# A change to a kernel

A Trainium2 kernel in raw Bass. Each change is traced through the code before it is run; then its result is given, and at the end why.

## The inputs

From the reference program:

~~~python
kernel_name = 'mk_perceiver_d1_seqx_r4_97f606'
~~~

The reference program's inputs, by name, type and shape:

~~~text
x: float32 [1, 128, 256]
ctx_1024: float32 [1, 12544, 256]
L0_xattn_Wq: float32 [256, 256]
L0_xattn_bq: float32 [256]
L0_xattn_Wk: float32 [256, 256]
L0_xattn_bk: float32 [256]
L0_xattn_Wv: float32 [256, 256]
L0_xattn_bv: float32 [256]
L0_xattn_Wo: float32 [256, 256]
L0_xattn_bo: float32 [256]
L0_attn_in_proj_w: float32 [1024, 256]
L0_attn_in_proj_b: float32 [1024]
L0_attn_conv_w: float32 [512, 1, 4]
L0_attn_conv_b: float32 [512]
L0_attn_dt_w: float32 [512, 512]
L0_attn_dt_b: float32 [512]
L0_attn_b_w: float32 [512, 512]
L0_attn_c_w: float32 [512, 512]
L0_attn_A_log: float32 [512]
L0_attn_D_param: float32 [512]
L0_attn_out_w: float32 [256, 512]
L0_attn_out_b: float32 [256]
L0_ffn_W_exp: float32 [256, 1024]
L0_ffn_b_exp: float32 [1024]
L0_ffn_up_weights: float32 [10, 512, 2, 2]
L0_ffn_up_bias: float32 [1024]
L0_ffn_down_weights: float32 [10, 512, 2, 2]
L0_ffn_W_con: float32 [1024, 256]
L0_ffn_b_con: float32 [256]
L0_ffn_down_bias: float32 [256]
~~~

## The kernel

This version passes the check below. Parts that the changes do not touch are left out, as marked.

~~~python
from contextlib import ExitStack
import concourse.bass as bass
from concourse import mybir
F32 = mybir.dt.float32
F32R = mybir.dt.float32r
ALU = mybir.AluOpType
ACT = mybir.ActivationFunctionType
AX_X = mybir.AxisListType.X
P = 128
D = 256
DC = D // P
NQ = 128
NK = 12544
H = 16
DH = D // H
TK = 128
CT = 2
CK = TK * CT
NCH = NK // CK
GP = 4
VW = 32
STACK = 3
K_COPIES = 2 * GP
ONE_ROW = 32 * STACK
INNER = 512
IC = INNER // P
TAPS = 4
HID = 1024
HC = HID // P
STAGES = 10
LN_EPS = 1e-5
SUM_LIMIT = 1e30
WARM = (12, 20, 8, 10, 2)
assert NCH * CK == NK and NCH % 2 == 1 and H * DH == D and 4 * 32 == P
def perceiver_block(nc: bass.Bass, A):
    with ExitStack() as ctx:
        def sb(name, shape, dt=F32):
            return ctx.enter_context(nc.sbuf_tensor(name, shape, dt))
        def pb(name, shape, dt=F32):
            return ctx.enter_context(nc.psum_tensor(name, shape, dt))
        def sem(name):
            return ctx.enter_context(nc.semaphore(name))
        ident = sb("ident", [P, P])
        side = sb("side", [P, 2])
        x_tok = sb("x_tok", [P, D])
# ... lines 46 to 52 left out
        wv = sb("wv", [P, DC, D])
# ... lines 54 to 56 left out
        wv_hi = sb("wv_hi", [P, DC, D], F32R)
        wv_lo = sb("wv_lo", [P, DC, D], F32R)
# ... lines 59 to 63 left out
        q_hi = sb("q_hi", [P, 2, 2, NQ], F32R)
        q_lo = sb("q_lo", [P, 2, 2, NQ], F32R)
        q_stack = sb("q_stack", [P, 2, GP, 2, NQ], F32R)
# ... lines 67 to 69 left out
        k_hi = [sb(f"k_hi{i}", [P, 2, CK], F32R) for i in range(2)]
# ... lines 71 to 73 left out
        mx = sb("mx", [P, H])
# ... lines 75 to 81 left out
        ok = sb("ok", [P, H])
# ... lines 83 to 115 left out
        down_y = [sb(f"down_y{i}", [P, HID]) for i in range(2)]
        prod = [sb(f"prod{i}", [P, HID]) for i in range(2)]
        stage_w = [sb(f"stage_w{i}", [P, 2, HID]) for i in range(2)]
        e_con = [t[:, :, :, :].rearrange("p t h c -> p (t h c)").rearrange("p (m d) -> p m d", d=D) for t in v_sb]
# ... lines 120 to 123 left out
        acc = pb("acc", [P, 4, NQ])
        scores = [pb(f"scores{i}", [P, 2 * 512]) for i in range(2)]
        k_ps = [pb(f"k_ps{i}", [P, 2, CK]) for i in range(2)]
        v_ps = pb("v_ps", [P, CT, D])
        mixer_w_in = sem("mixer_w_in")
        x_in, consts_in, wq_in, wk_in, wv_in, wo_in, mixer_in, ffn_in = (sem(n) for n in (
            "x_in", "consts_in", "wq_in", "wk_in", "wv_in", "wo_in", "mixer_in", "ffn_in"))
        raw_in = [sem("raw_in0"), sem("raw_in1")]
        stacked = [sem("stacked0"), sem("stacked1")]
        wk_split, wv_split = sem("wk_split"), sem("wv_split")
        split_hi, split = sem("split_hi"), sem("split")
        k_done, v_done = sem("k_done"), sem("v_done")
        k_hi_done, k_lo_done = sem("k_hi_done"), sem("k_lo_done")
        v_ready = sem("v_ready")
        scored, exped, weighed = sem("scored"), sem("exped"), sem("weighed")
        pool_const = sem("pool_const")
        xn_ready, xn_turned, xn_T_ready = sem("xn_ready"), sem("xn_turned"), sem("xn_T_ready")
        var_ready, std_ready = sem("var_ready"), sem("std_ready")
        q_done, q_ready, q_stacked = sem("q_done"), sem("q_ready"), sem("q_stacked")
        max_scored, max_read, max_turned, shift_ready, shift_in = (sem(n) for n in (
            "max_scored", "max_read", "max_turned", "shift_ready", "shift_in"))
        acc_copied, acc_turned, attn_ready, attn_turned, attn_T_ready, wo_done, x1_ready = (sem(n) for n in (
            "acc_copied", "acc_turned", "attn_ready", "attn_turned", "attn_T_ready", "wo_done", "x1_ready"))
        in_done_x, in_done_z, halved, conv_ready, conv_tanhed, z_tanhed, u_ready = (sem(n) for n in (
            "in_done_x", "in_done_z", "halved", "conv_ready", "conv_tanhed", "z_tanhed", "u_ready"))
        dt_done, b_done, c_done, dt_abs, dt_log, dt_arg, decay_ready, b_ready, c_ready, neg_a_ready = (
            sem(n) for n in ("dt_done", "b_done", "c_done", "dt_abs", "dt_log", "dt_arg", "decay_ready",
                             "b_ready", "c_ready", "neg_a_ready"))
        y_ready, out_proj_done, h_done, h_ready, gelu_ready, con_done, y_out_ready, out_written = (
            sem(n) for n in ("y_ready", "out_proj_done", "h_done", "h_ready", "gelu_ready", "con_done",
                             "y_out_ready", "out_written"))
        stage_in = [sem("stage_in0"), sem("stage_in1")]
        ok_ready, ok_turned, ok_known = sem("ok_ready"), sem("ok_turned"), sem("ok_known")
        (g_raw, g_hi, g_split, g_k, g_k_hi, g_k_copied, g_k_lo, g_scored, g_read, g_v, g_v_ready, g_exped,
         g_weighed, g_turned, g_shift, g_shift_in, g_zeroed, g_acc_copied, g_acc_turned, g_attn,
         g_attn_turned, g_attn_T, g_wo_done, g_maxed) = (sem("g_" + n) for n in (
             "raw", "hi", "split", "k", "k_hi", "k_copied", "k_lo", "scored", "read", "v", "v_ready", "exped",
             "weighed", "turned", "shift", "shift_in", "zeroed", "acc_copied", "acc_turned", "attn",
             "attn_turned", "attn_T", "wo_done", "maxed"))
        g_step = sem("g_step")
# ... lines 164 to 166 left out
        butterflies_done = sem("butterflies_done")
        e_turned, e_copied = sem("e_turned"), sem("e_copied")
        dve_step, act_step = sem("dve_step"), sem("act_step")
        def row_on_all(name):
            return A[name].partition_broadcast(P)
        def per_channel(tile, n, width):
            return tile[:, 0:n].unsqueeze(2).broadcast_to([P, n, width])
        block = ctx.enter_context(nc.Block())
        LAST = NCH - 1
        class Chunk:
            def __init__(self, c, par, nth, number=None):
                self.c, self.par, self.nth, self.number = c, par, nth, number
            def later(self, n):
                return Chunk(self.c + n, (self.par + n) % 2, self.nth + (n + self.par) // 2,
                             None if self.number is None else self.number + n)
            def has(self, n):
                return self.number is None or self.number + n <= LAST
        def peeled(c):
            return Chunk(c, c % 2, c // 2 + 1, c)
        def over_chunks(eng, step):
            step(peeled(0))
            with eng.Fori(0, (NCH - 5) // 2) as n:
                step(Chunk(2 * n + 1, 1, n + 1))
                step(Chunk(2 * n + 2, 0, n + 2))
            for c in range(NCH - 4, NCH):
                step(peeled(c))
        def wait_from(eng, s, value, k, first):
            if k.number is None or k.number >= first:
                eng.wait_ge(s, value)
        def unless_ok(eng, general):
            eng.wait_ge(ok_known, 1)
            good = eng.value_load(ok_flag[0:1, 0:1], min_val=0, max_val=1)
            with eng.If(good == 0):
                general()
            with eng.Else():
                eng.nop()
        @block.sync
        def _(sp):
            def load_context(k):
                wait_from(sp, split, k.c - 1, k, 2)
                sp.dma_start(raw[k.par][:, :, :],
                             A["ctx"][bass.ds(k.c, 1), :, :, :].rearrange("c p k n -> (c p) k n")
                             ).then_inc(raw_in[k.par], 16)
            def copy_k_hi(par, copied):
                for r in range(2):
                    for j in range(GP):
                        sp.dma_start(k_stack[par][32 * r:32 * r + 32, :, j, :].bitcast(F32),
                                     k_hi[par][32 * j:32 * j + 32, :, :].bitcast(F32)).then_inc(copied, 16)
            def load_shift(landed):
                sp.dma_start(q_stack[ONE_ROW:ONE_ROW + 1, :, :, :, :].rearrange("o g j s q -> o (g j s q)")
                             .bitcast(F32), neg_max[:, :].bitcast(F32)).then_inc(landed, 16)
            def stack_k(k):
                sp.wait_ge(k_hi_done, k.c + 1)
                wait_from(sp, scored, 4 * k.c - 4, k, 2)
                copy_k_hi(k.par, stacked[k.par])
            sp.dma_start(x_tok[:, :], A["x"][0]).then_inc(x_in, 16)
            sp.dma_start(ident[:, :], A["ident"]).then_inc(consts_in, 16)
            sp.dma_start(wk[:, :, :], A["wk"]).then_inc(wk_in, 16)
            load_context(peeled(0))
            sp.dma_start(bk[:, :], A["bk"]).then_inc(wk_in, 16)
            sp.dma_start(side[:, :], A["side"]).then_inc(consts_in, 16)
            sp.dma_start(wq[:, :, :], A["wq"]).then_inc(wq_in, 16)
            sp.dma_start(bq[:, :], A["bq"]).then_inc(wq_in, 16)
            load_context(peeled(1))
            sp.dma_start(wv[:, :, :], A["wv"]).then_inc(wv_in, 16)
            for t in range(CT):
                sp.dma_start(bv2[:, t, :], row_on_all("bv")).then_inc(wv_in, 16)
            stack_k(peeled(0))
            sp.wait_ge(q_ready, 4)
            for r, part in enumerate((q_hi, q_lo, q_hi)):
                for j in range(GP):
                    sp.dma_start(q_stack[32 * r:32 * r + 32, :, j, :, :].bitcast(F32),
                                 part[32 * j:32 * j + 32, :, :, :].bitcast(F32)).then_inc(q_stacked, 16)
            load_context(peeled(2))
            load_context(peeled(3))
            stack_k(peeled(1))
            sp.dma_start(wo[:, :, :], A["wo"]).then_inc(wo_in, 16)
            sp.dma_start(bo[:, :], row_on_all("bo")).then_inc(wo_in, 16)
            sp.wait_ge(pool_const, 1)
            sp.wait_ge(shift_ready, 1)
            load_shift(shift_in)
            def load_late():
                for to, name in ((in_w, "in_w"), (conv_w, "conv_w")):
                    sp.dma_start(to[:, :, :], A[name]).then_inc(mixer_in, 16)
                for to, name in ((in_b, "in_b"), (conv_b, "conv_b"), (dt_b, "dt_b"), (a_log, "a_log"),
                                 (d_par, "d_par")):
                    sp.dma_start(to[:, :], A[name]).then_inc(mixer_in, 16)
                for to, name in ((dt_w, "dt_w"), (b_w, "b_w"), (c_w, "c_w"), (out_w, "out_w")):
                    sp.dma_start(to[:, :, :], A[name]).then_inc(mixer_w_in, 16)
                sp.dma_start(out_b[:, :], row_on_all("out_b")).then_inc(mixer_w_in, 16)
                sp.dma_start(up_bias[:, :], A["up_bias"]).then_inc(ffn_in, 16)
                sp.dma_start(out_bias[:, 0, :], row_on_all("b_con")).then_inc(ffn_in, 16)
                sp.dma_start(out_bias[:, 1, :], row_on_all("down_bias")).then_inc(ffn_in, 16)
            def step(k):
                if k.has(4):
                    load_context(k.later(4))
                if k.has(2):
                    stack_k(k.later(2))
                if k.number == LAST - 2:
                    load_late()
            over_chunks(sp, step)
            def general():
                def load(n):
                    sp.dma_start(raw[0][:, :, :],
                                 A["ctx"][bass.ds(n, 1), :, :, :].rearrange("c p k n -> (c p) k n")
                                 ).then_inc(g_raw, 16)
                def sweep(before):
                    load(0)
                    with sp.Fori(0, NCH - 1) as n:
                        sp.wait_ge(g_k_hi, n + (before + 1))
                        copy_k_hi(0, g_k_copied)
                        load(n + 1)
                    sp.wait_ge(g_k_hi, before + NCH)
                    copy_k_hi(0, g_k_copied)
# ... lines 281 to 289 left out
        def _(pe):
            def times_wk(par):
                terms = ((wk_hi, c_hi), (wk_lo, c_hi), (wk_hi, c_lo))
                for g in range(2):
                    n = 0
                    for w, c in terms:
                        for kc in range(DC):
                            last = pe.matmul(k_ps[par][:, g, :], w[:, kc, g * P:(g + 1) * P],
                                             c[par][:, kc, :], start=(n == 0), stop=(n == 5))
                            n += 1
                return last
            def project_k(k):
                pe.wait_ge(split, k.c + 1)
                wait_from(pe, k_lo_done, k.c - 1, k, 2)
                times_wk(k.par).then_inc(k_done, 1)
            def times_wv(par):
                terms = ((c_hi, wv_hi), (c_hi, wv_lo), (c_lo, wv_hi))
                for t in range(CT):
                    n = 0
                    for c, w in terms:
                        for kc in range(DC):
                            last = pe.matmul(v_ps[:, t, :], c[par][:, kc, t * TK:(t + 1) * TK],
                                             w[:, kc, :], start=(n == 0), stop=(n == 5))
                            n += 1
                return last
            def project_v(k):
                pe.wait_ge(split, k.c + 1)
                wait_from(pe, v_ready, k.c, k, 1)
                times_wv(k.par).then_inc(v_done, 1)
            def times_q(par, i):
                t, g = i // 2, i % 2
                for j in range(GP):
                    last = pe.matmul(scores[i % 2][:, j * 2 * NQ:(j + 1) * 2 * NQ],
                                     k_stack[par][:, g, j, t * TK:(t + 1) * TK],
                                     q_stack[:, g, j, :, :], start=True, stop=True)
                return last
            def score(k, i):
                if i == 0:
                    pe.wait_ge(stacked[k.par], 16 * K_COPIES * k.nth)
                    pe.wait_ge(k_lo_done, k.c + 1)
                times_q(k.par, i).then_inc(scored, 1)
            def times_probs(par, i, begin=False):
                t, g = i // 2, i % 2
                for h in range(8):
                    last = pe.matmul(acc[32 * (h % 4):32 * (h % 4) + VW, 2 * g + h // 4, :],
                                     v_sb[par][:, t, 8 * g + h, :], probs[i][:, h, :],
                                     start=(begin and h < 4), stop=False, skip_group_check=True)
                return last
            def weigh(k, i, begin=False):
                times_probs(k.par, i, begin).then_inc(weighed, 1)
            def scores_by_query(b):
                for i in range(4):
                    g, j, s = b // 2, 2 * (b % 2) + i // 2, i % 2
                    last = pe.matmul(scores[b % 2][:, i * CK:(i + 1) * CK], q_stack[0:ONE_ROW, g, j, s, :],
                                     k_stack[0][0:ONE_ROW, g, j, :], start=True, stop=True)
                return last
            def out_attention(copied, turned, ready, a_turned, a_ready, done, between=lambda: None):
                pe.wait_ge(copied, 1)
                for b in range(4):
                    last = pe.transpose(scores[0][:, b * P:(b + 1) * P], acc_sb[:, b, :], ident[:, :])
                last.then_inc(turned, 1)
                pe.wait_ge(ready, 1)
                for kc in range(DC):
                    last = pe.transpose(scores[1][:, kc * NQ:(kc + 1) * NQ], attn[:, kc * P:(kc + 1) * P],
                                        ident[:, :])
                last.then_inc(a_turned, 1)
                between()
                pe.wait_ge(a_ready, 1)
                pe.wait_ge(wo_in, 32)
                for kc in range(DC):
                    last = pe.matmul(v_ps[:, 0, :], attn_T[:, kc, :], wo[:, kc, :],
                                     start=(kc == 0), stop=(kc == DC - 1))
                last.then_inc(done, 1)
            pe.wait_ge(consts_in, 32)
            def keep_warm(n):
                for _ in range(n):
                    pe.matmul(acc[:, :, :].rearrange("p a q -> p (a q)"), wk_hi[:, 0, 0:P],
                              k_stack[0][:, 0, 0:2, :].rearrange("p j n -> p (j n)"), start=True, stop=True)
            def turn_normed(nth, to):
                pe.wait_ge(xn_ready, nth)
                for kc in range(DC):
                    last = pe.transpose(to[:, kc * NQ:(kc + 1) * NQ], xn_tok[:, kc * P:(kc + 1) * P],
                                        ident[:, :])
                last.then_inc(xn_turned, 1)
                pe.wait_ge(xn_T_ready, nth)
            turn_normed(1, scores[0])
            pe.wait_ge(wk_split, 1)
            project_k(peeled(0))
            pe.wait_ge(wq_in, 32)
            for g in range(2):
                for kc in range(DC):
                    last = pe.matmul(scores[1][:, g * NQ:(g + 1) * NQ], wq[:, kc, g * P:(g + 1) * P],
                                     xn_T[:, kc, :], start=(kc == 0), stop=(kc == DC - 1))
            last.then_inc(q_done, 1)
            pe.wait_ge(wv_split, 1)
            project_v(peeled(0))
            project_k(peeled(1))
            pe.wait_ge(q_stacked, 16 * STACK * GP)
            pe.wait_ge(stacked[0], 16 * K_COPIES)
            pe.wait_ge(k_lo_done, 1)
            for b in range(4):
                if b >= 2:
                    pe.wait_ge(max_read, b - 1)
                scores_by_query(b).then_inc(max_scored, 1)
            pe.wait_ge(max_read, 4)
            pe.transpose(acc[0:H, 0, :], mx[:, :], ident[:, :]).then_inc(max_turned, 1)
            pe.wait_ge(shift_in, 16)
            pe.wait_ge(pool_const, 1)
            def step(k):
                if k.has(1):
                    project_v(k.later(1))
                for i in range(4):
                    if k.number != 0 or i >= 2:
                        pe.wait_ge(exped, 4 * k.c + i - 1)
                    score(k, i)
                    if i < 2:
                        if k.number != 0:
                            weigh(k.later(1), i + 2)
                    else:
                        if i == 2:
                            pe.wait_ge(v_ready, k.c + 1)
                        weigh(k, i - 2, begin=(k.number == 0 and i == 2))
                    if i == 1 and k.has(2):
                        project_k(k.later(2))
            over_chunks(pe, step)
            for i in (2, 3):
                pe.wait_ge(exped, 4 * LAST + i + 1)
                weigh(peeled(LAST), i)
            def turn_ok():
                pe.wait_ge(ok_ready, 1)
                pe.transpose(scores[1][0:1, 512:512 + P], ok_row[:, :], ident[:, :]).then_inc(ok_turned, 1)
            out_attention(acc_copied, acc_turned, attn_ready, attn_turned, attn_T_ready, wo_done, turn_ok)
            def general():
                with pe.Fori(0, NCH) as n:
                    pe.wait_ge(g_split, n + 1)
                    times_wk(0).then_inc(g_k, 1)
                    pe.wait_ge(g_k_copied, 16 * K_COPIES * n + 16 * K_COPIES)
                    pe.wait_ge(g_k_lo, n + 1)
                    for b in range(4):
                        if b >= 2:
                            pe.wait_ge(g_read, 4 * n + (b - 1))
                        scores_by_query(b).then_inc(g_scored, 1)
                pe.wait_ge(g_read, 4 * NCH)
                pe.transpose(acc[0:H, 0, :], mx[:, :], ident[:, :]).then_inc(g_turned, 1)
                pe.wait_ge(g_shift_in, 16)
                pe.wait_ge(g_zeroed, 1)
                with pe.Fori(0, NCH) as n:
                    pe.wait_ge(g_split, n + (NCH + 1))
                    times_wk(0).then_inc(g_k, 1)
                    times_wv(0).then_inc(g_v, 1)
                    pe.wait_ge(g_k_copied, 16 * K_COPIES * n + 16 * K_COPIES * (NCH + 1))
                    pe.wait_ge(g_k_lo, n + (NCH + 1))
                    pe.wait_ge(g_v_ready, n + 1)
                    for i in range(4):
                        times_q(0, i).then_inc(g_scored, 1)
                        pe.wait_ge(g_exped, 4 * n + (i + 1))
                        times_probs(0, i).then_inc(g_weighed, 1)
                out_attention(g_acc_copied, g_acc_turned, g_attn, g_attn_turned, g_attn_T, g_wo_done)
            unless_ok(pe, general)
            keep_warm(WARM[0])
            turn_normed(2, scores[1])
            pe.wait_ge(mixer_in, 16 * 7)
            for e in range(2 * IC):
                for kc in range(DC):
                    last = pe.matmul(scores[0][:, e * NQ:(e + 1) * NQ], in_w[:, kc, e * P:(e + 1) * P],
                                     xn_T[:, kc, :], start=(kc == 0), stop=(kc == DC - 1))
                if e == IC - 1:
                    last.then_inc(in_done_x, 1)
            last.then_inc(in_done_z, 1)
            pe.wait_ge(butterflies_done, 1)
            for b in range(4):
                if b >= 2:
                    pe.wait_ge(e_copied, b - 1)
                for i in range(4):
                    m, s = 2 * b + i // 2, i % 2
                    last = pe.transpose(k_ps[b % 2][:, i // 2, s * P:(s + 1) * P],
                                        down_y[s][:, m * P:(m + 1) * P], ident[:, :])
                last.then_inc(e_turned, 1)
            keep_warm(WARM[1])
            pe.wait_ge(mixer_w_in, 16 * 5)
            for w, to, done in ((dt_w, scores[1][:, 0:512], dt_done), (b_w, scores[1][:, 512:1024], b_done),
                                (c_w, v_ps[:, :, :].rearrange("p t n -> p (t n)"), c_done)):
                for kc in range(IC):
                    pe.wait_ge(u_ready, kc // 2 + 1)
                    for e in range(IC):
                        last = pe.matmul(to[:, e * NQ:(e + 1) * NQ], w[:, kc, e * P:(e + 1) * P], u[:, kc, :],
                                         start=(kc == 0 and e == 0), stop=(kc == IC - 1),
                                         skip_group_check=True)
                last.then_inc(done, 1)
            keep_warm(WARM[2])
            for kc in range(IC):
                pe.wait_ge(y_ready, kc // 2 + 1)
                last = pe.matmul(k_ps[0][:, 0, :], y_mix[:, kc, :], out_w[:, kc, :],
                                 start=(kc == 0), stop=(kc == IC - 1))
            last.then_inc(out_proj_done, 1)
            keep_warm(WARM[3])
            turn_normed(3, scores[1])
            for m in range(HC):
# ... lines 488 to 490 left out
                if m % 4 == 3:
                    last.then_inc(h_done, 1)
            pe.wait_ge(e_copied, 4)
            keep_warm(WARM[4])
            for m in range(HC):
# ... lines 496 to 500 left out
        def _(act):
            def round_k(par):
                for g in range(2):
                    last = act.activation(k_hi[par][:, g, :], k_ps[par][:, g, :], ACT.Identity,
                                          bias=bk[:, g:g + 1])
                return last
            def k_high(k):
                act.wait_ge(k_done, k.c + 1)
                wait_from(act, stacked[k.par], 16 * K_COPIES * (k.nth - 1), k, 2)
                round_k(k.par).then_inc(k_hi_done, 1)
            def exp_scores(i):
                return act.activation(probs[i][:, :, :].rearrange("p h q -> p (h q)"), scores[i % 2][:, :],
                                      ACT.Exp, scale=DH ** -0.5)
            def negate_maxima():
                return act.activation(neg_max[:, :], acc[0:H, 0, :], ACT.Copy, scale=-1.0)
            def root(nth):
                act.wait_ge(var_ready, nth)
                act.activation(std[:, :], var[:, :], ACT.Sqrt).then_inc(std_ready, 1)
            root(1)
            act.wait_ge(wk_in, 32)
            k_high(peeled(0))
            k_high(peeled(1))
            act.wait_ge(max_turned, 1)
            negate_maxima().then_inc(shift_ready, 1)
            def step(k):
                for i in range(4):
                    act.wait_ge(scored, 4 * k.c + i + 1)
                    if k.number != 0:
                        act.wait_ge(weighed, 4 * k.c + i - 3)
                    exp_scores(i).then_inc(exped, 1)
                    if i == 1 and k.has(2):
                        k_high(k.later(2))
            over_chunks(act, step)
            act.wait_ge(weighed, 4 * NCH)
            act.activation(acc_sb[:, :, :], acc[:, :, :], ACT.Copy).then_inc(acc_copied, 1)
            def general():
                with act.Fori(0, NCH) as n:
# ... lines 538 to 541 left out
                with act.Fori(0, NCH) as n:
                    act.wait_ge(g_k, n + (NCH + 1))
                    round_k(0).then_inc(g_k_hi, 1)
                    for i in range(4):
                        act.wait_ge(g_scored, 4 * n + (4 * NCH + i + 1))
                        exp_scores(i).then_inc(g_exped, 1)
                act.wait_ge(g_weighed, 4 * NCH)
                act.activation(acc_sb[:, :, :], acc[:, :, :], ACT.Copy).then_inc(g_acc_copied, 1)
            unless_ok(act, general)
            root(2)
            act.wait_ge(mixer_in, 16 * 7)
            act.activation(half_in_b[:, :], in_b[:, IC:2 * IC], ACT.Copy, scale=0.5).then_inc(halved, 1)
            act.activation(half_conv_w[:, :, :], conv_w[:, :, :], ACT.Copy, scale=0.5).then_inc(halved, 1)
            act.activation(half_conv_b[:, :], conv_b[:, :], ACT.Copy, scale=0.5).then_inc(halved, 1)
            act.activation(neg_a[:, :], a_log[:, :], ACT.Exp).then_inc(act_step, 1)
            act.wait_ge(act_step, 1)
            act.activation(neg_a[:, :], neg_a[:, :], ACT.Copy, scale=-1.0).then_inc(neg_a_ready, 1)
            for half in range(2):
                act.wait_ge(conv_ready, half + 1)
                act.activation(c_tanh[:, 2 * half:2 * half + 2, :], conv[:, 2 * half:2 * half + 2, :],
                               ACT.Tanh).then_inc(conv_tanhed, 1)
            act.wait_ge(in_done_z, 1)
            act.wait_ge(halved, 1)
            for e in range(IC):
                last = act.activation(z_tanh[:, e, :], scores[0][:, (IC + e) * NQ:(IC + e + 1) * NQ], ACT.Tanh,
                                      scale=0.5, bias=half_in_b[:, e:e + 1])
            last.then_inc(z_tanhed, 1)
            for b in range(4):
                act.wait_ge(e_turned, b + 1)
                act.activation(e_con[b // 2][:, 2 * (b % 2):2 * (b % 2) + 2, :], k_ps[b % 2][:, :, :],
                               ACT.Copy).then_inc(e_copied, 1)
            act.wait_ge(dt_abs, 1)
            act.activation(dt_e[:, :, :], dt_a[:, :, :], ACT.Exp, scale=-1.0).then_inc(act_step, 1)
            act.wait_ge(act_step, 2)
            act.activation(dt_e[:, :, :], dt_e[:, :, :], ACT.Ln, bias=1.0).then_inc(dt_log, 1)
            act.wait_ge(dt_arg, 1)
            act.activation(decay[:, :, :], dt_x[:, :, :], ACT.Exp).then_inc(decay_ready, 1)
            act.wait_ge(b_done, 1)
            act.activation(b_t[:, :, :].rearrange("p e n -> p (e n)"), scores[1][:, 512:1024],
                           ACT.Tanh).then_inc(b_ready, 1)
            act.wait_ge(c_done, 1)
# ... lines 583 to 590 left out
        def _(dve):
            steps = {dve_step: 0, g_step: 0}
            def chain(ins, step=dve_step):
                steps[step] += 1
                ins.then_inc(step, 1)
                dve.wait_ge(step, steps[step])
            def split_weights(hi, lo, w):
                chain(dve.tensor_copy(hi[:, :, :], w[:, :, :]))
                return dve.tensor_tensor(lo[:, :, :], w[:, :, :], hi[:, :, :], ALU.subtract)
            def high_context(par):
                return dve.tensor_copy(c_hi[par][:, :, :], raw[par][:, :, :])
            def low_context(par):
                return dve.tensor_tensor(c_lo[par][:, :, :], raw[par][:, :, :], c_hi[par][:, :, :],
                                         ALU.subtract)
            def split_context(k):
                dve.wait_ge(raw_in[k.par], 16 * k.nth)
                if k.number is None or k.number >= 2:
                    dve.wait_ge(k_done, k.c - 1)
                    dve.wait_ge(v_done, k.c - 1)
                high_context(k.par).then_inc(split_hi, 1)
                dve.wait_ge(split_hi, k.c + 1)
                low_context(k.par).then_inc(split, 1)
            def rest_of_k(par):
                for g in range(2):
                    for j in range(GP):
                        pair = slice(32 * j, 32 * j + 32)
                        last = dve.scalar_tensor_tensor(
                            out=k_stack[par][64:96, g, j, :], in0=k_ps[par][pair, g, :],
                            scalar=bk[pair, g:g + 1], in1=k_hi[par][pair, g, :],
                            op0=ALU.add, op1=ALU.subtract)
                return last
            def k_low(k):
                dve.wait_ge(k_hi_done, k.c + 1)
                wait_from(dve, scored, 4 * k.c - 4, k, 2)
                rest_of_k(k.par).then_inc(k_lo_done, 1)
            def add_bv(par):
                return dve.tensor_tensor(v_sb[par][:, :, :, 0:DH].rearrange("p t h d -> p (t h) d"),
                                         v_ps[:, :, :].rearrange("p t (h d) -> p (t h) d", d=DH),
                                         bv2[:, :, :].rearrange("p t (h d) -> p (t h) d", d=DH), ALU.add)
            def v_out(k):
                dve.wait_ge(v_done, k.c + 1)
                wait_from(dve, weighed, 4 * k.c - 4, k, 2)
                add_bv(k.par).then_inc(v_ready, 1)
            def chunk_maxima(b, to):
                return dve.tensor_reduce(to[:, 4 * b:4 * b + 4],
                                         scores[b % 2][:, :].rearrange("p (h n) -> p h n", h=4), AX_X, ALU.max)
            def layer_norm(src, nth, ps, between=lambda: None):
                chain(dve.bn_stats(stats[:, :], src[:, :]))
                chain(dve.bn_aggr(mv[:, :], stats[:, :]))
                dve.tensor_scalar(var[:, :], mv[:, 1:2], LN_EPS, None, ALU.add).then_inc(var_ready, 1)
                dve.wait_ge(std_ready, nth)
                chain(dve.reciprocal(rstd[:, :], std[:, :]))
                chain(dve.scalar_tensor_tensor(out=newton[:, :], in0=rstd[:, :], scalar=var[:, 0:1],
                                               in1=rstd[:, :], op0=ALU.mult, op1=ALU.mult))
                chain(dve.tensor_scalar(newton[:, :], newton[:, :], -0.5, 1.5, ALU.mult, ALU.add))
                chain(dve.tensor_tensor(rstd[:, :], rstd[:, :], newton[:, :], ALU.mult))
                dve.tensor_scalar(xn_tok[:, :], src[:, :], mv[:, 0:1], rstd[:, 0:1],
                                  ALU.subtract, ALU.mult).then_inc(xn_ready, 1)
                between()
                dve.wait_ge(xn_turned, nth)
                dve.tensor_copy(xn_T[:, :, :], ps[:, 0:DC * NQ].rearrange("p (k n) -> p k n", k=DC)
                                ).then_inc(xn_T_ready, 1)
            def first_splits():
                dve.wait_ge(wk_in, 32)
                split_weights(wk_hi, wk_lo, wk).then_inc(wk_split, 1)
                split_context(peeled(0))
            dve.wait_ge(x_in, 16)
            layer_norm(x_tok, 1, scores[0], first_splits)
            k_low(peeled(0))
            dve.wait_ge(q_done, 1)
            dve.wait_ge(consts_in, 32)
            dve.wait_ge(wq_in, 32)
            for g in range(2):
                chain(dve.tensor_scalar(q_T[:, g, :], scores[1][:, g * NQ:(g + 1) * NQ], bq[:, g:g + 1],
                                        None, ALU.add))
            for s in range(2):
                dve.tensor_scalar(q_hi[:, :, s, :], q_T[:, :, :], side[:, s:s + 1], None,
                                  ALU.mult).then_inc(q_ready, 1)
            dve.wait_ge(q_ready, 2)
            for s in range(2):
                dve.scalar_tensor_tensor(out=q_lo[:, :, s, :], in0=q_T[:, :, :], scalar=side[:, s:s + 1],
                                         in1=q_hi[:, :, s, :], op0=ALU.mult,
                                         op1=ALU.subtract).then_inc(q_ready, 1)
            dve.wait_ge(wv_in, 48)
            split_weights(wv_hi, wv_lo, wv).then_inc(wv_split, 1)
            split_context(peeled(1))
            k_low(peeled(1))
            v_out(peeled(0))
            for b in range(4):
                dve.wait_ge(max_scored, b + 1)
                chunk_maxima(b, mx).then_inc(max_read, 1)
            split_context(peeled(2))
            def step(k):
                if k.has(1):
                    v_out(k.later(1))
                if k.has(3):
                    split_context(k.later(3))
                if k.has(2):
                    k_low(k.later(2))
            over_chunks(dve, step)
            dve.wait_ge(b_half, 1)
            dve.transpose(up_b_T[:, :], up_b[:, :]).then_inc(b_turned, 1)
            dve.wait_ge(wo_in, 32)
            chain(dve.tensor_tensor(x_bo[:, :], x_tok[:, :], bo[:, :], ALU.add))
            heads = scores[0][:, 0:512].rearrange("p (h c) -> p h c", c=VW)
            def out_attention(turned, ready, a_turned, a_ready, done, step, between=lambda: None):
                dve.wait_ge(turned, 1)
                chain(dve.reciprocal(r_sum[:, :], heads[:, :, DH]), step)
                dve.tensor_tensor(attn[:, :].rearrange("p (h d) -> p h d", d=DH), heads[:, :, 0:DH],
                                  per_channel(r_sum, H, DH), ALU.mult).then_inc(ready, 1)
                between()
                dve.wait_ge(a_turned, 1)
                dve.tensor_copy(attn_T[:, :, :], scores[1][:, 0:DC * NQ].rearrange("p (k n) -> p k n", k=DC)
                                ).then_inc(a_ready, 1)
                dve.wait_ge(done, 1)
                chain(dve.tensor_tensor(x1[:, :], x_bo[:, :], v_ps[:, 0, :], ALU.add), step)
            def check_sums():
                chain(dve.tensor_scalar(ok[:, :], heads[:, :, DH], SUM_LIMIT, None, ALU.is_le))
                dve.tensor_reduce(ok_row[:, :], ok[:, :], AX_X, ALU.min).then_inc(ok_ready, 1)
                dve.wait_ge(ok_turned, 1)
                chain(dve.tensor_reduce(ok_all[:, :], scores[1][0:1, 512:512 + P], AX_X, ALU.min))
                dve.tensor_copy(ok_flag[:, :], ok_all[:, :]).then_inc(ok_known, 1)
            out_attention(acc_turned, attn_ready, attn_turned, attn_T_ready, wo_done, dve_step, check_sums)
            def general():
                def split_next(nth):
                    dve.wait_ge(g_raw, 16 * nth)
                    high_context(0).then_inc(g_hi, 1)
                    dve.wait_ge(g_hi, nth)
                    low_context(0).then_inc(g_split, 1)
                with dve.Fori(0, NCH) as n:
                    split_next(n + 1)
                    dve.wait_ge(g_k_hi, n + 1)
                    rest_of_k(0).then_inc(g_k_lo, 1)
                    for b in range(4):
                        dve.wait_ge(g_scored, 4 * n + (b + 1))
                        chunk_maxima(b, ok).then_inc(g_maxed, 1)
                        dve.wait_ge(g_maxed, 4 * n + (b + 1))
                        dve.tensor_tensor(mx[:, 4 * b:4 * b + 4], mx[:, 4 * b:4 * b + 4],
                                          ok[:, 4 * b:4 * b + 4], ALU.max).then_inc(g_read, 1)
                dve.wait_ge(g_shift, 1)
                dve.memset(acc[:, :, :], 0.0).then_inc(g_zeroed, 1)
# ... lines 732 to 741 left out
            dve.wait_ge(mixer_in, 16 * 7)
            dve.wait_ge(pool_const, 1)
            dve.wait_ge(halved, 3)
            dve.wait_ge(in_done_x, 1)
# ... lines 746 to 764 left out
            for half, es in enumerate(halves):
                dve.wait_ge(conv_tanhed, half + 1)
                dve.scalar_tensor_tensor(out=u[:, es, :], in0=c_tanh[:, es, :], scalar=1.0,
                                         in1=conv[:, es, :], op0=ALU.add, op1=ALU.mult).then_inc(u_ready, 1)
            dve.wait_ge(mixer_w_in, 16 * 5)
            chain(dve.tensor_tensor(x2[:, :], x1[:, :], out_b[:, :], ALU.add))
# ... lines 771 to 777 left out
            dve.scalar_tensor_tensor(out=dt_a[:, :, :], in0=dt_x[:, :, :], scalar=-1.0, in1=dt_x[:, :, :],
                                     op0=ALU.mult, op1=ALU.max).then_inc(dt_abs, 1)
            chain(dve.tensor_tensor(d_u[:, :, :], d_u[:, :, :], gate[:, :, :], ALU.mult))
            dve.wait_ge(dt_log, 1)
# ... lines 782 to 785 left out
            dve.scalar_tensor_tensor(out=dt_x[:, :, :], in0=dt_x[:, :, :], scalar=1e-4,
                                     in1=per_channel(neg_a, IC, NQ), op0=ALU.add,
                                     op1=ALU.mult).then_inc(dt_arg, 1)
            dve.wait_ge(b_ready, 1)
            chain(dve.tensor_tensor(b_t[:, :, :], b_t[:, :, :], u[:, :, :], ALU.mult))
# ... lines 791 to 818 left out
            dve.wait_ge(con_done, 1)
            dve.tensor_tensor(y_out[:, :], x2[:, :], k_ps[1][:, 0, :], ALU.add).then_inc(y_out_ready, 1)
        @block.gpsimd
        def _(pool):
            steps = [0]
            def chain(ins):
                steps[0] += 1
                ins.then_inc(butterfly, 1)
                pool.wait_ge(butterfly, steps[0])
# ... lines 828 to 833 left out
            for t in v_sb:
                chain(pool.memset(t[:, :, :, DH:DH + 1], 1.0))
                chain(pool.memset(t[:, :, :, DH + 1:VW], 0.0))
            pool.memset(xb[:, :, 0:TAPS - 1], 0.0).then_inc(pool_const, 1)
            pool.wait_ge(pool_const, 1)
            for i in range(2):
                pool.dma_start(up_y[i][:, :], A["w_exp"][i]).then_inc(rows_in, 16)
                pool.dma_start(down_y[i][:, :], A["w_con"][i]).then_inc(rows_in, 16)
            pool.dma_start(up_b[:, :], A["b_exp"]).then_inc(rows_in, 16)
            pool.dma_start(up_bw[:, :, :, :], A["up_wb"]).then_inc(rows_in, 16)
# ... lines 844 to 860 left out
            def load_stage(n):
                name, row, _, _ = plan[n]
                pool.dma_start(stage_w[n % 2][:, :, :].rearrange("p a n -> p (a n)"),
                               A[name][row].partition_broadcast(P)).then_inc(stage_in[n % 2], 16)
# ... lines 865 to 867 left out
            for n, (_, _, s, slabs) in enumerate(plan):
# ... lines 869 to 871 left out
                for y in slabs:
# ... lines 873 to 879 left out
                    if n == len(plan) - 1 and y is slabs[-1]:
                        last.then_inc(butterflies_done, 1)
                        pool.wait_ge(butterflies_done, 1)
                    else:
                        chain(last)
# ... lines 885 to 890 left out
def kernel(**inputs):
# ... lines 892 to 895 left out
    at, mix, ffn = "L0_xattn_", "L0_attn_", "L0_ffn_"
    def rows(w):
        return np.ascontiguousarray(w.reshape(-1, P, w.shape[1]).transpose(1, 0, 2))
    def cols(b):
        return np.ascontiguousarray(b.reshape(-1, P).T)
    def stages(w, down):
        out = []
        for s in range(STAGES):
            v = w[s].reshape(HID // 2 ** (s + 1), 2 ** s, 2, 2)
            v = v.transpose(3, 0, 2, 1) if down else v.transpose(2, 0, 3, 1)
            out.append(v.reshape(2 * HID))
        return np.stack(out[::-1] if down else out)
    def bias_stages(w):
        rows_of = stages(w, False).reshape(STAGES, 2, 32, 32)
        low, high = rows_of[:5].transpose(2, 0, 1, 3), rows_of[5:].transpose(3, 0, 1, 2)
        return np.ascontiguousarray(np.concatenate([low, high], 1))
# ... lines 912 to 936 left out
    A = {k: nc.dram_tensor(k + "_dram", a.shape, F32, kind="ExternalInput").ap() for k, a in arrays.items()}
    A["out"] = nc.dram_tensor("out_dram", (1, NQ, D), F32, kind="ExternalOutput").ap()
# ... lines 939 to 942 left out
~~~

## The check

Each version is built for the chip and then run in the instruction-level simulator with its race detector on. The run must end, and the outputs must be finite and agree with the reference within bounds. A version can fail by a data race, a semaphore race, a deadlock, NaN or inf, wrong values, a read of memory that it has not written, or a refusal by the build. The simulator fills memory that was never written with NaN and refuses most reads of bytes that still belong to an earlier tile. The race detector takes semaphore waits and drains, with what follows from them, as order. Queue order serves between TensorE's matmuls and transposes, except in the row-tile case below; on another engine it does not order a compute instruction's write after an earlier compute instruction's read, whatever the distance. It also counts as data races, when nothing orders them, two engines on one PSUM bank and 32-partition quadrant, reads included; two matmuls from different row tiles of one tiling mode into one bank and quadrant; and two Pool instructions in which different Q7 cores both read or both write the same 16 partitions, the cores being counted from each operand's start partition. A wait on an engine's compute instruction covers its earlier compute instructions. Most reads of SBUF or PSUM bytes last written under another tensor's name are refused, padding included.

## Change 1, to the kernel above

~~~diff
--- before.py
+++ after.py
@@ -30,6 +30,8 @@
 STAGES = 10
 LN_EPS = 1e-5
 SUM_LIMIT = 1e30
+SUM_LEAST = 1e-10
+LOWEST = -3e38
 WARM = (12, 20, 8, 10, 2)
 assert NCH * CK == NK and NCH % 2 == 1 and H * DH == D and 4 * 32 == P
 def perceiver_block(nc: bass.Bass, A):
@@ -139,7 +141,8 @@
         pool_const = sem("pool_const")
         xn_ready, xn_turned, xn_T_ready = sem("xn_ready"), sem("xn_turned"), sem("xn_T_ready")
         var_ready, std_ready = sem("var_ready"), sem("std_ready")
-        q_done, q_ready, q_stacked = sem("q_done"), sem("q_ready"), sem("q_stacked")
+        q_done, q_ready = sem("q_done"), sem("q_ready")
+        q_hi_stacked, q_lo_stacked = sem("q_hi_stacked"), sem("q_lo_stacked")
         max_scored, max_read, max_turned, shift_ready, shift_in = (sem(n) for n in (
             "max_scored", "max_read", "max_turned", "shift_ready", "shift_in"))
         acc_copied, acc_turned, attn_ready, attn_turned, attn_T_ready, wo_done, x1_ready = (sem(n) for n in (
@@ -231,20 +234,19 @@
             sp.dma_start(wv[:, :, :], A["wv"]).then_inc(wv_in, 16)
             for t in range(CT):
                 sp.dma_start(bv2[:, t, :], row_on_all("bv")).then_inc(wv_in, 16)
+            load_context(peeled(2))
             stack_k(peeled(0))
             sp.wait_ge(q_ready, 4)
-            for r, part in enumerate((q_hi, q_lo, q_hi)):
-                for j in range(GP):
-                    sp.dma_start(q_stack[32 * r:32 * r + 32, :, j, :, :].bitcast(F32),
-                                 part[32 * j:32 * j + 32, :, :, :].bitcast(F32)).then_inc(q_stacked, 16)
-            load_context(peeled(2))
+            for j in range(GP):
+                sp.dma_start(q_stack[32:64, :, j, :, :].bitcast(F32),
+                             q_lo[32 * j:32 * j + 32, :, :, :].bitcast(F32)).then_inc(q_lo_stacked, 16)
+            sp.wait_ge(pool_const, 1)
+            sp.wait_ge(shift_ready, 1)
+            load_shift(shift_in)
             load_context(peeled(3))
             stack_k(peeled(1))
             sp.dma_start(wo[:, :, :], A["wo"]).then_inc(wo_in, 16)
             sp.dma_start(bo[:, :], row_on_all("bo")).then_inc(wo_in, 16)
-            sp.wait_ge(pool_const, 1)
-            sp.wait_ge(shift_ready, 1)
-            load_shift(shift_in)
             def load_late():
                 for to, name in ((in_w, "in_w"), (conv_w, "conv_w")):
                     sp.dma_start(to[:, :, :], A[name]).then_inc(mixer_in, 16)
@@ -381,36 +383,42 @@
                     last = pe.matmul(scores[1][:, g * NQ:(g + 1) * NQ], wq[:, kc, g * P:(g + 1) * P],
                                      xn_T[:, kc, :], start=(kc == 0), stop=(kc == DC - 1))
             last.then_inc(q_done, 1)
+            pe.wait_ge(k_hi_done, 1)
+            pe.wait_ge(q_ready, 2)
+            for g in range(2):
+                for j in range(GP):
+                    pair = slice(32 * j, 32 * j + 32)
+                    for s in range(2):
+                        h = 2 * j + s
+                        last = pe.matmul(scores[g][:, h * TK:(h + 1) * TK], q_hi[pair, g, s, :],
+                                         k_hi[0][pair, g, 0:TK], start=True, stop=True)
+                last.then_inc(max_scored, 1)
             pe.wait_ge(wv_split, 1)
             project_v(peeled(0))
             project_k(peeled(1))
-            pe.wait_ge(q_stacked, 16 * STACK * GP)
-            pe.wait_ge(stacked[0], 16 * K_COPIES)
-            pe.wait_ge(k_lo_done, 1)
-            for b in range(4):
-                if b >= 2:
-                    pe.wait_ge(max_read, b - 1)
-                scores_by_query(b).then_inc(max_scored, 1)
-            pe.wait_ge(max_read, 4)
+            pe.wait_ge(max_read, 2)
             pe.transpose(acc[0:H, 0, :], mx[:, :], ident[:, :]).then_inc(max_turned, 1)
+            pe.wait_ge(q_hi_stacked, 2 * GP)
+            pe.wait_ge(q_lo_stacked, 16 * GP)
             pe.wait_ge(shift_in, 16)
             pe.wait_ge(pool_const, 1)
             def step(k):
-                if k.has(1):
-                    project_v(k.later(1))
-                for i in range(4):
-                    if k.number != 0 or i >= 2:
-                        pe.wait_ge(exped, 4 * k.c + i - 1)
-                    score(k, i)
-                    if i < 2:
-                        if k.number != 0:
-                            weigh(k.later(1), i + 2)
-                    else:
-                        if i == 2:
-                            pe.wait_ge(v_ready, k.c + 1)
-                        weigh(k, i - 2, begin=(k.number == 0 and i == 2))
-                    if i == 1 and k.has(2):
+                for t in range(CT):
+                    for i in (2 * t, 2 * t + 1):
+                        if k.number != 0 or t > 0:
+                            pe.wait_ge(exped, 4 * k.c + i - 1)
+                        score(k, i)
+                    if t == 0 and k.number != 0:
+                        for i in (2, 3):
+                            weigh(k.later(1), i)
+                    if t == 1:
+                        pe.wait_ge(v_ready, k.c + 1)
+                        for i in (0, 1):
+                            weigh(k, i, begin=(k.number == 0 and i == 0))
+                    if t == 0 and k.has(2):
                         project_k(k.later(2))
+                    if t == 1 and k.has(1):
+                        project_v(k.later(1))
             over_chunks(pe, step)
             for i in (2, 3):
                 pe.wait_ge(exped, 4 * LAST + i + 1)
@@ -446,6 +454,15 @@
                         times_probs(0, i).then_inc(g_weighed, 1)
                 out_attention(g_acc_copied, g_acc_turned, g_attn, g_attn_turned, g_attn_T, g_wo_done)
             unless_ok(pe, general)
+            pe.wait_ge(butterflies_done, 1)
+            for b in range(4):
+                if b >= 2:
+                    pe.wait_ge(e_copied, b - 1)
+                for i in range(4):
+                    m, s = 2 * b + i // 2, i % 2
+                    last = pe.transpose(k_ps[b % 2][:, i // 2, s * P:(s + 1) * P],
+                                        down_y[s][:, m * P:(m + 1) * P], ident[:, :])
+                last.then_inc(e_turned, 1)
             keep_warm(WARM[0])
             turn_normed(2, scores[1])
             pe.wait_ge(mixer_in, 16 * 7)
@@ -456,15 +473,6 @@
                 if e == IC - 1:
                     last.then_inc(in_done_x, 1)
             last.then_inc(in_done_z, 1)
-            pe.wait_ge(butterflies_done, 1)
-            for b in range(4):
-                if b >= 2:
-                    pe.wait_ge(e_copied, b - 1)
-                for i in range(4):
-                    m, s = 2 * b + i // 2, i % 2
-                    last = pe.transpose(k_ps[b % 2][:, i // 2, s * P:(s + 1) * P],
-                                        down_y[s][:, m * P:(m + 1) * P], ident[:, :])
-                last.then_inc(e_turned, 1)
             keep_warm(WARM[1])
             pe.wait_ge(mixer_w_in, 16 * 5)
             for w, to, done in ((dt_w, scores[1][:, 0:512], dt_done), (b_w, scores[1][:, 512:1024], b_done),
@@ -519,9 +527,15 @@
             root(1)
             act.wait_ge(wk_in, 32)
             k_high(peeled(0))
-            k_high(peeled(1))
+            act.wait_ge(q_ready, 2)
+            act.wait_ge(pool_const, 1)
+            for r in (0, 2):
+                for j in range(GP):
+                    act.activation(q_stack[32 * r:32 * r + 32, :, j, :, :], q_hi[32 * j:32 * j + 32, :, :, :],
+                                   ACT.Copy).then_inc(q_hi_stacked, 1)
             act.wait_ge(max_turned, 1)
             negate_maxima().then_inc(shift_ready, 1)
+            k_high(peeled(1))
             def step(k):
                 for i in range(4):
                     act.wait_ge(scored, 4 * k.c + i + 1)
@@ -548,6 +562,10 @@
                 act.wait_ge(g_weighed, 4 * NCH)
                 act.activation(acc_sb[:, :, :], acc[:, :, :], ACT.Copy).then_inc(g_acc_copied, 1)
             unless_ok(act, general)
+            for b in range(4):
+                act.wait_ge(e_turned, b + 1)
+                act.activation(e_con[b // 2][:, 2 * (b % 2):2 * (b % 2) + 2, :], k_ps[b % 2][:, :, :],
+                               ACT.Copy).then_inc(e_copied, 1)
             root(2)
             act.wait_ge(mixer_in, 16 * 7)
             act.activation(half_in_b[:, :], in_b[:, IC:2 * IC], ACT.Copy, scale=0.5).then_inc(halved, 1)
@@ -566,10 +584,7 @@
                 last = act.activation(z_tanh[:, e, :], scores[0][:, (IC + e) * NQ:(IC + e + 1) * NQ], ACT.Tanh,
                                       scale=0.5, bias=half_in_b[:, e:e + 1])
             last.then_inc(z_tanhed, 1)
-            for b in range(4):
-                act.wait_ge(e_turned, b + 1)
-                act.activation(e_con[b // 2][:, 2 * (b % 2):2 * (b % 2) + 2, :], k_ps[b % 2][:, :, :],
-                               ACT.Copy).then_inc(e_copied, 1)
+            act.preload_act_table_set("natural_log_exp_and_others")
             act.wait_ge(dt_abs, 1)
             act.activation(dt_e[:, :, :], dt_a[:, :, :], ACT.Exp, scale=-1.0).then_inc(act_step, 1)
             act.wait_ge(act_step, 2)
@@ -656,7 +671,9 @@
                 split_context(peeled(0))
             dve.wait_ge(x_in, 16)
             layer_norm(x_tok, 1, scores[0], first_splits)
-            k_low(peeled(0))
+            dve.wait_ge(wv_in, 48)
+            split_weights(wv_hi, wv_lo, wv).then_inc(wv_split, 1)
+            split_context(peeled(1))
             dve.wait_ge(q_done, 1)
             dve.wait_ge(consts_in, 32)
             dve.wait_ge(wq_in, 32)
@@ -671,22 +688,21 @@
                 dve.scalar_tensor_tensor(out=q_lo[:, :, s, :], in0=q_T[:, :, :], scalar=side[:, s:s + 1],
                                          in1=q_hi[:, :, s, :], op0=ALU.mult,
                                          op1=ALU.subtract).then_inc(q_ready, 1)
-            dve.wait_ge(wv_in, 48)
-            split_weights(wv_hi, wv_lo, wv).then_inc(wv_split, 1)
-            split_context(peeled(1))
+            for g in range(2):
+                dve.wait_ge(max_scored, g + 1)
+                dve.tensor_reduce(mx[:, 8 * g:8 * g + 8], scores[g][:, :].rearrange("p (h n) -> p h n", h=8),
+                                  AX_X, ALU.max).then_inc(max_read, 1)
+            k_low(peeled(0))
+            v_out(peeled(0))
+            split_context(peeled(2))
             k_low(peeled(1))
-            v_out(peeled(0))
-            for b in range(4):
-                dve.wait_ge(max_scored, b + 1)
-                chunk_maxima(b, mx).then_inc(max_read, 1)
-            split_context(peeled(2))
             def step(k):
+                if k.has(2):
+                    k_low(k.later(2))
+                if k.has(3):
+                    split_context(k.later(3))
                 if k.has(1):
                     v_out(k.later(1))
-                if k.has(3):
-                    split_context(k.later(3))
-                if k.has(2):
-                    k_low(k.later(2))
             over_chunks(dve, step)
             dve.wait_ge(b_half, 1)
             dve.transpose(up_b_T[:, :], up_b[:, :]).then_inc(b_turned, 1)
@@ -706,6 +722,8 @@
                 chain(dve.tensor_tensor(x1[:, :], x_bo[:, :], v_ps[:, 0, :], ALU.add), step)
             def check_sums():
                 chain(dve.tensor_scalar(ok[:, :], heads[:, :, DH], SUM_LIMIT, None, ALU.is_le))
+                chain(dve.scalar_tensor_tensor(out=ok[:, :], in0=heads[:, :, DH], scalar=SUM_LEAST,
+                                               in1=ok[:, :], op0=ALU.is_ge, op1=ALU.mult))
                 dve.tensor_reduce(ok_row[:, :], ok[:, :], AX_X, ALU.min).then_inc(ok_ready, 1)
                 dve.wait_ge(ok_turned, 1)
                 chain(dve.tensor_reduce(ok_all[:, :], scores[1][0:1, 512:512 + P], AX_X, ALU.min))
@@ -717,6 +735,7 @@
                     high_context(0).then_inc(g_hi, 1)
                     dve.wait_ge(g_hi, nth)
                     low_context(0).then_inc(g_split, 1)
+                chain(dve.memset(mx[:, :], LOWEST), g_step)
                 with dve.Fori(0, NCH) as n:
                     split_next(n + 1)
                     dve.wait_ge(g_k_hi, n + 1)
~~~

### Trace

1. The hunks, in order.
- Constants `SUM_LEAST` and `LOWEST` are added.
- `q_stacked` becomes `q_hi_stacked` and `q_lo_stacked`.
- SP: `load_context(peeled(2))` moves ahead of `stack_k(peeled(0))`; only `q_lo` is stacked by DMA; `load_shift` moves ahead of context 3.
- PE prologue: sixteen new matmuls on 32-partition slices of `q_hi` and `k_hi[0]` write `scores[g]`; `max_scored` and `max_read` count to 2; the `q_stacked`, `stacked[0]` and `k_lo_done` waits go.
- PE `step` is reordered by `t`.
- PE `down_y` transposes into `k_ps` move up to follow `unless_ok` (two hunks).
- ACT copies `q_hi` into `q_stack` rows 0-31 and 64-95; `k_high(peeled(1))` moves later.
- ACT `e_con` copies move up (two hunks); `preload_act_table_set` is added.
- DVE: the `wv` split and `split_context(1)` move earlier; two reduces fill `mx`; the prologue tail and `step` are reordered.
- `check_sums` gains a lower bound; DVE `general` gains a memset of `mx`.

2. Geometry of the new matmuls. The line is `pe.matmul(scores[g][:, h * TK:(h + 1) * TK], q_hi[pair, g, s, :], k_hi[0][pair, g, 0:TK], start=True, stop=True)` with `pair = slice(32 * j, 32 * j + 32)` and `h = 2 * j + s`. Both operands are float32r in SBUF, start at partition 32j and span 32 partitions. The output is 128 partitions by 128 fp32 columns. The Trainium skill, TensorE: Matmul & The Clock Gate, states that the row of the tile position follows the start partition of the two operands, at 0, 32, 64 or 96. So j = 0..3 are four different row tiles of one tiling mode.

`scores[g]` is `[P, 1024]` fp32, 4 KiB per partition, two banks. The PSUM tensors `acc` 2 KiB, `scores` 2 × 4 KiB, `k_ps` 2 × 2 KiB and `v_ps` 2 KiB add to 16 KiB, all eight banks. For g = 0:
- j = 0: h = 0, 1, columns 0-255, first bank, row tile 0.
- j = 1: h = 2, 3, columns 256-511, first bank, row tile 32.
- j = 2: h = 4, 5, columns 512-767, second bank, row tile 64.
- j = 3: h = 6, 7, columns 768-1023, second bank, row tile 96.

g = 1 repeats this in `scores[1]`.

3. Does anything order h = 1 (row tile 0) against h = 2 (row tile 32)? Both write the first bank of `scores[0]` on all four quadrants. The only waits, `pe.wait_ge(k_hi_done, 1)` and `pe.wait_ge(q_ready, 2)`, stand before the loop. The only increment, `last.then_inc(max_scored, 1)`, sits after the `j` loop, and PE never waits on it. Queue order does not serve across row tiles under the check. The Trainium skill, PSUM — Partial Sum Buffer, states that different row tiles may not use one bank at the same time, that software must synchronise them, and that such writes into one bank and quadrant raise a collision or give wrong sums. The removed `scores_by_query` calls used `0:ONE_ROW` from partition 0 for every matmul, a single row tile. The new loop issues an unordered pair of row tiles in one bank four times: j = 0/1 and j = 2/3, for each g. This holds on every schedule.

4. Is that loop reached, or does the prologue stop first? PE: `turn_normed(1)` needs `xn_ready` and `xn_T_ready`. DVE's `first_splits` needs `wk_in` 32 and `raw_in[0]` 16, both issued by SP before any wait. `project_k(0)` gets `split` 1 and raises `k_done` 1; ACT `k_high(0)` raises `k_hi_done` 1. DVE next needs `wv_in` 48 and `raw_in[1]` 16, issued before SP's first wait, which is `split >= 1` in `load_context(peeled(2))`. It then passes `q_done` 1 and raises `q_ready` to 2. Both PE waits are met, so the loop runs.

5. Earlier accesses. The DMA of context 2 overwrites `raw[0]` after `split >= 1`, raised by `low_context(0)`, the last reader. The new matmuls overwrite `scores[0]`, last read by the `xn_T` copy, which PE awaited through `xn_T_ready`. They overwrite `scores[1]`, read by the `q_T` adds, which are chained ahead of the `q_ready` increments that PE waits for. `q_hi` is written before `q_ready` 2 and `k_hi[0]` before `k_hi_done` 1. These accesses are ordered.

6. Rest of the prologue. DVE reduces after `max_scored` 1 and 2 read different tensors from those PE is still writing: the g = 0 reduce reads `scores[0]` while PE fills `scores[1]`. Head index 8g + 2j + s matches the old `4b + i` with `j = 2 * (b % 2) + i // 2`. `project_v(0)` has `wv_split`, `project_k(1)` has `split` 2, the transpose has `max_read` 2, ACT negates, SP loads the shift. ACT's eight copies give `q_hi_stacked` 8 = `2 * GP`; four DMAs give `q_lo_stacked` 64 = `16 * GP`. The copies change start partition between input and output; the Trainium skill does not say whether ScalarE allows that. The `q_stack` memsets on Pool are left out; SP's `q_lo` DMAs precede its `pool_const` wait, as the old stacking did, while ACT waits on it. SP's `load_context(3)` needs `split` 2 and `stack_k(1)` needs `k_hi_done` 2, raised after the negation. No cycle forms.

7. The reordered loop. For c = 0: scores 0 and 1, `project_k(2)` (`split` 3, `k_lo_done` 1), then `exped` 1 and 2 before scores 2 and 3, `v_ready` 1, weighs 0 and 1, `project_v(1)`. For c = 1: `exped` 3 and 4, then weighs 2 and 3 of chunk 0. `weighed` keeps its order 4c + i + 1. DVE step c: `k_low(c+2)` needs `scored` 4c + 4, `split_context(c+3)` needs `k_done` and `v_done` c + 2, `v_out(c+1)` needs `v_done` c + 2. PE gives all of these in step c, needing only `split` c + 3, `k_lo_done` c + 1 and `v_ready` c + 1 from DVE step c − 1. At c = 48, `v_ready` 49 comes from DVE step 47. The counts close.

8. Tail. The moved transposes write `k_ps` after `ok_known`, which DVE raises after its last `k_low`. The `e_con` copies overwrite `v_sb` after ACT's `weighed >= 196`. `butterflies_done` depends on Pool lines that are left out. The `general` bodies are partly left out, and whether `g_step` counts suit the new `chain` cannot be read. `preload_act_table_set` cannot be judged from the printed code. The shift now comes from 128 keys and from the high parts `q_hi` and `k_hi` only; the bounds in `check_sums` send a bad sum to `general`.

9. Weighing. The row-tile bank conflict of step 3 is certain on every schedule, lies in the prologue, and follows only ordered accesses. The unknowns, a refusal of the partition-shifting copies, of float32r row tiles or of the preload call, rest on no printed rule. The forecast is a data race on the first bank of `scores[0]`, between the matmuls of j = 0 and j = 1.

Verdict before the run: it fails with a data race (chance of passing: 6 in 100).

### Result

The version failed with a data race.

~~~text
PsumBankConflict: PSUM bank conflict (core 0): PE WRITE(scores0) and the earlier PE WRITE(scores0) both use PSUM bank 1, partitions 0-31, and nothing orders them: the earlier instruction is PE instruction #20 and engine PE is only synchronized with PE instructions through #18. PSUM collision: two Tensor Engine matmuls from different row tiles (stationary operands at SBUF partitions 0 and 32, tiling mode 32x128) write the same PSUM bank quadrant (partitions 0-127 and 0-127) without ordering. The PE array runs different row tiles of one tiling mode concurrently; on trn2 this is NRT error 1004 (PSUM_COLLISION) at 4 or more fp32 columns per matmul and silently wrong sums at 1-2 columns.
Prior Instruction I-317 :  PE Matmult out=[dt.float32@scores0_set+128:[[1024, 128], [1, 128]]] in=[dt.float32r@k_hi0_set:[[512, 32], [1, 128]], dt.float32r@q_hi_set+128:[[512, 32], [1, 128]]] start_tensor_calc=True stop_tensor_calc=True tile_size=(32, 128) tile_position=(0, 0) 
Current Instruction I-318 :  PE Matmult out=[dt.float32@scores0_set+256:[[1024, 128], [1, 128]]] in=[dt.float32r@k_hi0_set+16384:[[512, 32], [1, 128]], dt.float32r@q_hi_set+16384:[[512, 32], [1, 128]]] start_tensor_calc=True stop_tensor_calc=True tile_size=(32, 128) tile_position=(32, 0) 
~~~

## Trying a fix

Step 3 found this fault: PE instruction #20, at position (0, 0), and its successor, at (32, 0), write `scores0` columns 128-255 and 256-383 in one bank unordered. Each of the four row tiles needs its own bank; `scores` offers exactly four, and the maxima must follow that layout.

~~~diff
--- before.py
+++ after.py
@@ -386,12 +386,13 @@
             pe.wait_ge(k_hi_done, 1)
             pe.wait_ge(q_ready, 2)
-            for g in range(2):
-                for j in range(GP):
-                    pair = slice(32 * j, 32 * j + 32)
+            for j in range(GP):
+                pair = slice(32 * j, 32 * j + 32)
+                for g in range(2):
                     for s in range(2):
-                        h = 2 * j + s
-                        last = pe.matmul(scores[g][:, h * TK:(h + 1) * TK], q_hi[pair, g, s, :],
+                        col = 512 * (j % 2) + (2 * g + s) * TK
+                        last = pe.matmul(scores[j // 2][:, col:col + TK], q_hi[pair, g, s, :],
                                          k_hi[0][pair, g, 0:TK], start=True, stop=True)
-                last.then_inc(max_scored, 1)
+                if j % 2 == 1:
+                    last.then_inc(max_scored, 1)
             pe.wait_ge(wv_split, 1)
             project_v(peeled(0))
@@ -689,8 +690,13 @@
                                          in1=q_hi[:, :, s, :], op0=ALU.mult,
                                          op1=ALU.subtract).then_inc(q_ready, 1)
-            for g in range(2):
-                dve.wait_ge(max_scored, g + 1)
-                dve.tensor_reduce(mx[:, 8 * g:8 * g + 8], scores[g][:, :].rearrange("p (h n) -> p h n", h=8),
-                                  AX_X, ALU.max).then_inc(max_read, 1)
+            for b in range(2):
+                dve.wait_ge(max_scored, b + 1)
+                for g in range(2):
+                    for i in range(2):
+                        h, col = 8 * g + 4 * b + 2 * i, 512 * i + 2 * TK * g
+                        last = dve.tensor_reduce(mx[:, h:h + 2],
+                                                 scores[b][:, col:col + 2 * TK].rearrange("p (h n) -> p h n", h=2),
+                                                 AX_X, ALU.max)
+                last.then_inc(max_read, 1)
             k_low(peeled(0))
             v_out(peeled(0))
~~~

Row tile j alone writes bank j % 2 of `scores[j // 2]`, four blocks of 128 columns filling its 512, so no two row tiles meet in a bank. Eight reduces cover `mx` columns 8g + 2j + s once each. `max_scored` and `max_read` still end at 2, and each covers earlier work on its engine. The remaining risk is a hidden fault in the reordered loops, the tail or left-out lines; the printed counts close, so passing is more likely. Chance of passing: 77 in 100.

The patched version passed the check.

The run bears out the bank layout, in the simulator and not on a chip. The new `mx` mapping rests on reading the indices: a wrong but moderate shift could cancel when `attn` is formed by dividing by the row sums, so a pass alone does not prove it. The patch cures the fault and adds no wait; it gives up two wide reduces for eight narrower ones. "Each of the four row tiles needs its own bank" is too strong: a semaphore wait between two row tiles in one bank would order them too. No other printed place needs mending.

## Why change 1 failed

The Trainium skill, PSUM — Partial Sum Buffer, and the message agree on the deciding rule: different row tiles of one tiling mode must not write one bank and quadrant unsynchronised. Before the change `scores_by_query` read `0:ONE_ROW` for every matmul, one row tile, so queue order protected it. A chip would be harmed: that page reports error 1004 from four fp32 columns per matmul, and these write 128 (not run on a chip).

The trace in hindsight. Step 3 decided it, on the column table of step 2. Step 7 places two signals a step too late: `k_done` c + 2 comes from `project_k(c+1)`, in PE step c − 1 and not step c, and `k_lo_done` c + 1 comes from `k_low(c)`, in DVE step c − 2 and not step c − 1 (from the prologue for the first chunks). Neither changes the counts. The trace named no second fault, and none showed in the run of the patched version. Steps 6 and 8 rested in part on left-out lines: the Pool memsets, `butterflies_done`, the `general` bodies. The patched version keeps the partition-shifting ACT copies, the float32r row tiles and `preload_act_table_set` and passes, so the build and simulator accept them; that settles nothing about the chip. Whether `general` ran, and so whether the `g_step` counts fit, is not shown.

To carry over. When a change adds matmuls whose operands start at different partitions (0, 32, 64, 96), tabulate the PSUM bank and quadrants of each output. Matmuls from two row tiles of one tiling mode that write the same bank and quadrant must be moved apart or ordered, by a semaphore wait or a drain for example, since TensorE queue order does not separate them.
